# A change to a kernel

A Trainium2 kernel in raw Bass. Each change is traced through the code before it is run; then its result is given, and at the end why.

## The inputs

The reference program's inputs, by name, type and shape:

~~~text
x: float32 [64, 256, 257, 2]
L0_tok_sqrt_eig: float32 [1, 256, 257]
L0_tok_pct: float32 [257, 256, 256]
L0_attn_K: float32 [512, 512]
L0_attn_temperature: float32 [1]
L0_attn_bias: float32 [1]
L0_ffn_W: float32 [7, 160, 160]
L0_ffn_b: float32 [7, 160]
~~~

## The kernel

This version passes the check below. Parts that the changes do not touch are left out, as marked.

~~~python
from contextlib import ExitStack
import math
import numpy as np
import concourse.bass as bass
from concourse import mybir
F32 = mybir.dt.float32
F32R = mybir.dt.float32r
U32 = mybir.dt.uint32
BF16 = mybir.dt.bfloat16
ACT = mybir.ActivationFunctionType
ALU = mybir.AluOpType
AX_X = mybir.AxisListType.X
P = 128
NB, NLAT, MMAX, NLON = 64, 256, 257, 512
TILES = NLAT // P
CH = NLON // P
EPS = 1e-5
GM = 4
GROUPS = (MMAX - 1) // GM
RING1 = 8
SETS = 4
PARTS = GM // 2
LEAD = 20
HELD = 12
FROM = P - HELD * GM // 2
ROW = 40
OUT_LO, OUT_W = 128, 32
FAR = 1048576.0
HALF = NLON // 2
Q = NLON // 4
RE_EVEN, IM_EVEN, RE_ODD, IM_ODD = (0, Q + 1), (Q + 1, 2 * Q), (2 * Q, 3 * Q), (3 * Q, 4 * Q)
DFT_COLS = IM_ODD[1]
MID = 5
WCOLS = 2 * P
TJ = 8
MAGIC = 12582912.0
LAYERS = MID + 1
TOK = TJ * P
STEPS = NB * NLAT // TOK
TILES5 = 5
DVE_HI, ACT_HI = (0, 2, 4), (1, 3)
AHEAD = NB - 5
WEIGHTS = NB - 4
HIGHEST = 3.4028235e38
def wait(eng, sem, value):
    if isinstance(value, int) and value <= 0:
        return
    eng.wait_ge(sem, value)
class OnChip:
    def __init__(self, nc, ctx):
        def sb(name, shape, dt=F32):
            return ctx.enter_context(nc.sbuf_tensor(name, shape, dt))
# ... lines 53 to 60 left out
        self.bias = sb("bias", [P, 1])
        self.rows = sb("rows", [P, TILES])
        self.count_i = sb("count_i", [P, 1], U32)
        self.dc = sb("dc", [NB, NLAT])
        self.rec0 = sb("rec0", [P, 8, ROW])
        self.rec_filled = ctx.enter_context(nc.semaphore("rec_filled"))
        self.hold_at = (nc.sbuf_base + 31) // 32 * 32
        self.hold = sb("hold", [P, HELD * GM, NLAT])
    def add_ffn(self, nc, ctx):
        def sb(name, shape, dt=F32):
            return ctx.enter_context(nc.sbuf_tensor(name, shape, dt))
        self.W5 = sb("W5", [P, MID, P + 32])
        self.W7 = sb("W7", [P, P + 32])
        self.fb = sb("fb", [P, 13])
        self.sel = sb("sel", [64, 2])
        self.iota = sb("iota", [P, 16])
        self.Wf = sb("Wf", [P, MID, WCOLS])
        self.W1f = sb("W1f", [64, 4, P])
def stage1_spectrum(nc, const, xs_in, pct_in, se_in, K_in, FT_in, others, spec):
    with ExitStack() as ctx:
        def sb(name, shape, dt=F32):
            return ctx.enter_context(nc.sbuf_tensor(name, shape, dt))
        def sem(name):
            return ctx.enter_context(nc.semaphore(name))
        xg = sb("xg", [P, RING1, GM * 2, P])
        pg = sb("pg", [P, RING1, GM * 2, NLAT])
        cg = sb("cg", [P, SETS, GM * 2, P])
        se = sb("se", [P, MMAX * 2])
        stage = sb("stage", [P, 2, 2 * GM, NLAT])
        hold = const.hold
# ... lines 91 to 94 left out
        bank = [ctx.enter_context(nc.psum_tensor(f"s1b{i}", [P, 2, NLAT], F32)) for i in range(8)]
        se_loaded = sem("se_loaded")
        top_loaded = sem("top_loaded")
        top_scaled = sem("top_scaled")
        top_summed = sem("top_summed")
        top_kept = sem("top_kept")
        loaded = [sem(f"s1_loaded{i}") for i in range(RING1)]
        scaled = sem("s1_scaled")
        summed = sem("s1_summed")
        copied = sem("s1_copied")
        stored = [sem(f"s1_stored{i}") for i in range(2)]
        const_loaded = sem("const_loaded")
        pe_KF = sem("pe_KF")
        act_KF = sem("act_KF")
        pe_G = sem("pe_G")
        act_Ghi = sem("act_Ghi")
        dve_Glo = sem("dve_Glo")
        block = ctx.enter_context(nc.Block())
        KF_AFTER = {3: 0, 5: 1, 7: 2, 9: 3}
        G_AFTER = {11: 0, 13: 1, 15: 2, 17: 3}
        GLO_AFTER = {14: 0, 16: 1, 18: 2, 19: 3}
        def side(c):
            return bank[6 + c % 2][:, :, :].rearrange("p m w -> p (m w)")
        def groups(eng, group):
            for g in range(LEAD):
                group(g, g % RING1)
            with eng.Fori(LEAD, GROUPS - HELD - RING1 + 1, RING1) as g0:
                for u in range(RING1):
                    group(g0 + u, (LEAD + u) % RING1)
            for g in range(GROUPS - HELD, GROUPS):
                group(g, g % RING1)
        @block.sync
        def _(sp):
            def load(g, b):
                sp.dma_start(xg[:, b], xs_in[:, bass.ds(g * GM * 2, GM * 2), :]).then_inc(loaded[b], 16)
                sp.dma_start(pg[:, b], pct_in[:, bass.ds(g * GM * 2, GM * 2), :]).then_inc(loaded[b], 16)
            sp.dma_start(se[:, :], se_in).then_inc(se_loaded, 16)
            sp.dma_start(x_top, xs_in[:, GROUPS * GM * 2:, :]).then_inc(top_loaded, 16)
            sp.dma_start(p_top, pct_in[:, GROUPS * GM * 2:, :]).then_inc(top_loaded, 16)
            for b in range(RING1):
                load(b, b)
                if b == 1:
                    for dst, src in ((Kf, K_in), (FT, FT_in), *others):
                        sp.dma_start(dst, src).then_inc(const_loaded, 16)
            with nc.sync.Fori(RING1, GROUPS - RING1 + 1, RING1) as g0:
                for b in range(RING1):
                    sp.wait_ge(summed, g0 * PARTS + (b - RING1 + 1) * PARTS)
                    load(g0 + b, b)
        @block.vector
        def _(dve):
            def se_view(g):
                v = se[:, bass.ds(g * GM * 2, GM * 2)]
                return v.unsqueeze(2).to_broadcast([P, GM * 2, P])
            def group(g, b):
                if isinstance(g, int):
                    dve.wait_ge(loaded[b], 32 * (g // RING1) + 32)
                else:
                    dve.wait_ge(loaded[b], g * (32 // RING1) + (32 - b * (32 // RING1)))
                wait(dve, summed, (g - SETS + 1) * PARTS)
                nc.vector.tensor_tensor(
                    cg[:, b % SETS], xg[:, b], se_view(g), ALU.mult).then_inc(scaled, 1)
                if isinstance(g, int) and g in GLO_AFTER:
                    c = GLO_AFTER[g]
                    dve.wait_ge(act_Ghi, c + 1)
                    nc.vector.tensor_tensor(const.Glo[:, c], side(c), const.Ghi[:, c].bitcast(F32),
                                            ALU.subtract).then_inc(dve_Glo, 1)
            dve.wait_ge(se_loaded, 16)
            dve.wait_ge(top_loaded, 32)
            nc.vector.tensor_tensor(
                c_top, x_top,
                se[:, GROUPS * GM * 2:].unsqueeze(2).to_broadcast([P, 2, P]), ALU.mult).then_inc(top_scaled, 1)
            nc.vector.memset(const.rec0[:, :, 1:ROW], 0.0).then_inc(const.rec_filled, 1)
            nc.vector.memset(const.rec0[:, :, 0:1], FAR).then_inc(const.rec_filled, 1)
            groups(nc.vector, group)
        @block.tensor
        def _(pe):
            def group(g, b):
                sets = 3 if isinstance(g, int) and g < LEAD else SETS
                at = g % sets if isinstance(g, int) else b % SETS
                pe.wait_ge(scaled, g + 1)
                wait(pe, copied, (g - sets + 1) * PARTS)
                for part in range(PARTS):
                    for m in (2 * part, 2 * part + 1):
                        for h in range(2):
                            last = nc.tensor.matmul(bank[at * PARTS + part][:, m % 2, :],
                                                    cg[:, b % SETS, m * 2 + h, :], pg[:, b, m * 2 + h, :],
                                                    start=(h == 0), stop=(h == 1))
                    last.then_inc(summed, 1)
                if isinstance(g, int) and g in KF_AFTER:
                    c = KF_AFTER[g]
                    if c == 0:
                        pe.wait_ge(const_loaded, 16 * (2 + len(others)))
                        pe.wait_ge(top_kept, 1)
                    wait(pe, act_KF, c - 1)
                    for d in range(CH):
                        last = nc.tensor.matmul(side(c), Kf[:, d, c * P:(c + 1) * P], FT[:, d, :],
                                                start=(d == 0), stop=(d == CH - 1))
                    last.then_inc(pe_KF, 1)
                if isinstance(g, int) and g in G_AFTER:
                    c = G_AFTER[g]
                    pe.wait_ge(act_KF, CH)
                    wait(pe, dve_Glo, c - 1)
                    for e in range(CH):
                        last = nc.tensor.matmul(side(c), KF[:, e, c * P:(c + 1) * P], FT[:, e, :],
                                                start=(e == 0), stop=(e == CH - 1))
                    last.then_inc(pe_G, 1)
                if isinstance(g, int) and g == LEAD - 1:
                    pe.wait_ge(dve_Glo, CH)
                    pe.wait_ge(copied, LEAD * PARTS)
            pe.wait_ge(top_scaled, 1)
            for h in range(2):
                last = nc.tensor.matmul(bank[7][:, 1, :], c_top[:, h, :], p_top[:, h, :],
                                        start=(h == 0), stop=(h == 1))
            last.then_inc(top_summed, 1)
            groups(nc.tensor, group)
        @block.scalar
        def _(act):
            def group(g, b):
                first, lead = isinstance(g, int) and g == 0, isinstance(g, int) and g < LEAD
                held = isinstance(g, int) and g >= GROUPS - HELD
                at = g % 3 if lead else b % SETS
                half, row = (b // 2) % 2, (b % 2) * GM
                act.wait_ge(summed, g * PARTS + 1)
                if b % 2 == 0 and not held:
                    if isinstance(g, int):
                        wait(act, stored[half], 32 * (g // 4))
                    else:
                        act.wait_ge(stored[half], g * 8 - 16 * half)
                for j in range(PARTS):
                    if j > 0:
                        act.wait_ge(summed, g * PARTS + j + 1)
                    if first and j == 0:
                        nc.scalar.copy(const.dc[:, :], bank[0][0:NB, 0, :])
                    if held:
                        to = hold[:, (g - GROUPS + HELD) * GM + 2 * j:(g - GROUPS + HELD) * GM + 2 * j + 2, :]
                    else:
                        to = stage[:, half, row + 2 * j:row + 2 * j + 2, :]
                    nc.scalar.copy(to, bank[at * PARTS + j][:, :, :]).then_inc(copied, 1)
                    if first and j == 0:
                        act.wait_ge(copied, 1)
                        act.wait_ge(top_summed, 1)
                        nc.scalar.copy(stage[0:NB, 0, 0, :], bank[7][0:NB, 1, :]).then_inc(top_kept, 1)
                        act.wait_ge(top_kept, 1)
                if b % 2 == 1 and not held:
                    act.wait_ge(copied, g * PARTS + PARTS)
                    for c in range(2):
                        act.dma_start(spec[:, bass.ds(g * GM + (c * NLAT - GM), 2 * GM), :],
                                      stage[c * NB:(c + 1) * NB, half]).then_inc(stored[half], 16)
                if lead and g in KF_AFTER:
                    c = KF_AFTER[g]
                    act.wait_ge(pe_KF, c + 1)
                    nc.scalar.copy(KF[:, c], side(c)).then_inc(act_KF, 1)
                if lead and g in G_AFTER:
                    c = G_AFTER[g]
                    act.wait_ge(pe_G, c + 1)
                    nc.scalar.copy(const.Ghi[:, c], side(c)).then_inc(act_Ghi, 1)
            groups(nc.scalar, group)
            for half in range(2):
                act.wait_ge(stored[half], 32 * ((GROUPS - HELD) // 4))
def stage2_blocks(nc, const, ffn_consts, spec, recs, rs, out):
    with ExitStack() as ctx:
        def sb(name, shape, dt=F32):
            return ctx.enter_context(nc.sbuf_tensor(name, shape, dt))
        def sem(name):
            return ctx.enter_context(nc.semaphore(name))
# ... lines 260 to 268 left out
        sb("early", [P, 10752])
        def place(name, at, shape, dt=F32):
            return nc.alloc_sbuf_tensor_at(name, shape, dt, offset=at)
        xt = place("xt", early_at, [P, 4, 4, NLAT])
        sphi = place("sphi", early_at + 16384, [P, 2, CH, NLAT], F32R)
        splo = place("splo", early_at + 24576, [P, 2, CH, NLAT], F32R)
# ... lines 275 to 287 left out
        feat = place("feat", held_at + 39424, [P, TJ, 64])
        xin = place("xin", held_at + 41472, [64, TJ * P], F32R)
        y = place("y", held_at + 45568, [P, 512])
        h = sb("h", [P, 4, TILES, NLON])
        hhi = sb("hhi", [P, 2, TILES, NLON], F32R)
        hlo = sb("hlo", [P, 2, TILES, NLON], F32R)
        squares = sb("squares", [P, 2, TILES, NLON])
        keylo = sb("keylo", [P, CH, NLAT], F32R)
        rrow = sb("rrow", [P, 2, NLAT])
        lsc = sb("lsc", [P, TILES, NLAT])
        th = sb("th", [P, TILES, NLAT])
        lg = sb("lg", [P, TILES, NLAT])
        pr = sb("pr", [P, TILES, NLAT])
# ... lines 301 to 334 left out
        ps_dft = [ctx.enter_context(nc.psum_tensor(f"ps_dft{i}", [P, NLON], F32)) for i in range(2)]
        ps_k = [ctx.enter_context(nc.psum_tensor(f"ps_k{i}", [P, NLON], F32)) for i in range(2)]
        ps_av = [ctx.enter_context(nc.psum_tensor(f"ps_av{i}", [P, NLON], F32)) for i in range(2)]
        ps_l = ctx.enter_context(nc.psum_tensor("ps_l", [P, TILES, NLAT], F32))
        ps_pT = ctx.enter_context(nc.psum_tensor("ps_pT", [P, TILES, NLAT], F32))
# ... lines 340 to 344 left out
        consts_set = sem("consts_set")
# ... lines 346 to 349 left out
        dcT_set = sem("dcT_set")
        x_loaded = [sem(f"x_loaded{i}") for i in range(4)]
# ... lines 352 to 360 left out
        act_sphi = sem("act_sphi")
# ... lines 362 to 414 left out
        dve_res = sem("dve_res")
        dve_hot = sem("dve_hot")
        scattered = sem("scattered")
        block = ctx.enter_context(nc.Block())
        FIRST, LAST = -1, NB + 2
        LOOP = (7, NB - 5)
        def settled(eng):
            eng.nop(nofuse=True)
        def slots(eng, slot):
            for i in range(FIRST, LOOP[0]):
                slot(i, i % 4, lambda n: 0 <= n < NB)
            with eng.Fori(LOOP[0], LOOP[1] - 3, 4) as i0:
                for u in range(4):
                    slot(i0 + u, (LOOP[0] + u) % 4, lambda n: True)
            for i in range(LOOP[1], LAST + 1):
                slot(i, i % 4, lambda n: 0 <= n < NB)
        def steps(eng, body, phases=1):
            known = []
            def count_now():
                if not known:
                    eng.wait_ge(count_set, 2)
                    known.append(eng.value_load(const.count_i[0:1, 0:1], min_val=0, max_val=NB * NLAT))
                return known[0]
            body(0, 0, lambda: eng.If(count_now() > TOK))
            count = count_now()
            with eng.Fori(1, STEPS - 1 + phases, phases) as s0:
                for u in range(phases):
                    s = s0 + u
                    with eng.If(count > s * TOK):
                        body(s, (1 + u) % phases, lambda: eng.If(count > (s + 1) * TOK))
        @block.sync
        def _(sp):
            def load(n, k):
                sp.dma_start(xt[:, k].rearrange("p (h q) w -> p h (q w)", h=2),
                             spec[n].rearrange("(h p q) w -> p h (q w)", h=2, q=2)).then_inc(x_loaded[k], 16)
            for n in range(4):
                sp.dma_start(xt[0:FROM, n].rearrange("p (h q) w -> p h (q w)", h=2),
                             spec[n].rearrange("(h p q) w -> p h (q w)", h=2, q=2)[0:FROM]).then_inc(x_loaded[n], 16)
                for c in range(2):
                    sp.dma_start(xt[FROM:P, n, 2 * c:2 * c + 2, :].rearrange("p q w -> p (q w)"),
                                 const.hold[c * NB + n:c * NB + n + 1, :, :].rearrange("o (p q) w -> o p (q w)", q=2)
                                 ).then_inc(x_loaded[n], 16)
            def store_held(j0, j1):
                m0 = NLAT - HELD * GM
                for j in range(j0, j1):
                    for c in range(2):
                        sp.dma_start(spec[4:NB, c * NLAT + m0 + 8 * j:c * NLAT + m0 + 8 * j + 8, :],
                                     const.hold[c * NB + 4:c * NB + NB, 8 * j:8 * j + 8, :]).then_inc(hold_stored, 16)
            def empty_records(q0, q1):
                empty = recs.rearrange("(q p r) w -> q p r w", p=P, r=8)
                for q in range(q0, q1):
                    sp.dma_start(empty[q], const.rec0[:, :, :]).then_inc(rec_emptied, 16)
            store_held(0, 1)
            sp.wait_ge(const.rec_filled, 2)
            def load_records(s, u):
                sp.dma_start(rt[:, u], recs[bass.ds(s * TOK, TOK), :]
                             .rearrange("(p j) w -> p j w", p=P)).then_inc(rec_loaded[u], 16)
            def load_in_range(s, u):
                load_records(nc.s_assert_within(s, 0, STEPS - 1), u)
            def body(s, u, coming):
                with coming():
                    sp.wait_ge(rec_used, s + 1)
                    sp.nop(nofuse=True)
                    load_in_range(s + 1, 1 - u)
            def slot(i, k, has):
                if has(i):
                    sp.wait_ge(pool_rstd1, i + 1)
                    sp.dma_start(rs[i].rearrange("(p t) -> p t", p=P), rstd1[:, k, :]).then_inc(rs_written, 16)
                    wait(sp, dve_scaled, i - 1)
                    sp.wait_ge(rs_written, i * 16 + 16)
                    sp.dma_start(rrow[:, k % 2], rs[i].unsqueeze(0).to_broadcast([P, NLAT])).then_inc(rrow_loaded[k % 2], 16)
                if isinstance(i, int) and 0 <= i < 3:
                    store_held(1 + 2 * i, min(3 + 2 * i, 6))
                if isinstance(i, int) and i == 2:
                    sp.wait_ge(hold_stored, 16 * HELD)
                    for n in range(2):
                        sp.wait_ge(pe_dft, n * 2 + 2)
                        sp.wait_ge(act_sphi, n + 1)
                        sp.wait_ge(dve_splo, n + 1)
                        load(n + 4, n)
                if has(i) and has(i + 4) and not (isinstance(i, int) and i < 2):
                    sp.wait_ge(pe_dft, i * 2 + 2)
                    sp.wait_ge(act_sphi, i + 1)
                    sp.wait_ge(dve_splo, i + 1)
                    load(i + 4, k)
                if isinstance(i, int) and 2 <= i < 7:
                    empty_records((0, 1, 5, 9, 13)[i - 2], (1, 5, 9, 13, 16)[i - 2])
                if isinstance(i, int) and i == LOOP[1]:
                    for dst, src in ffn_consts:
                        sp.dma_start(dst, src).then_inc(ffn_loaded, 16)
                if isinstance(i, int) and i == AHEAD + 3:
                    for r in range(4):
                        sp.wait_ge(rec_sent[r], 32 * ((AHEAD - r + 3) // 4))
                    sp.wait_ge(rec_used, 1)
                    load_records(0, 0)
                if has(i - 2):
                    sp.wait_ge(act_out, (i - 2) * 2 + 2)
                    sp.dma_start(out[i - 2].rearrange("(t p) w -> p t w", p=P),
                                 o[:, k % 2]).then_inc(out_stored[k % 2], 16)
# ... lines 514 to 518 left out
        def _(pe):
            def product3(out_ap, pairs):
                n = len(pairs)
                for j, (whi, wlo, mhi, mlo) in enumerate(pairs):
                    nc.tensor.matmul(out_ap, whi, mhi, start=(j == 0), stop=False)
                    nc.tensor.matmul(out_ap, whi, mlo, start=False, stop=False)
                    last = nc.tensor.matmul(out_ap, wlo, mhi, start=False, stop=(j == n - 1))
                return last
            def keys(i, k):
                pe.wait_ge(act_sphi, i + 1)
                pe.wait_ge(dve_splo, i + 1)
                wait(pe, act_keyhi, i * 2)
                wait(pe, dve_keylo, i * 2)
                for b in range(2):
                    for e in (2 * b, 2 * b + 1):
                        last = product3(ps_k[b][:, (e % 2) * NLAT:(e % 2 + 1) * NLAT],
                                        [(Ghi[:, d, e * P:(e + 1) * P], Glo[:, d, e * P:(e + 1) * P],
                                          sphi[:, k % 2, d, :], splo[:, k % 2, d, :]) for d in range(CH)])
                    last.then_inc(pe_key, 1)
            def probs_T(n):
                pe.wait_ge(act_exp, n * 2 + 2)
                wait(pe, act_pThi, n * 2)
                wait(pe, dve_pTlo, n * 2)
                for t in range(TILES):
                    for s in range(TILES):
                        last = nc.tensor.transpose(ps_pT[:, s, t * P:(t + 1) * P],
                                                   pr[:, t, s * P:(s + 1) * P], ident[:, :])
                last.then_inc(pe_pT, 1)
            def inverse_dft(n, k):
                pe.wait_ge(x_loaded[k], n * 4 + (48 - 4 * k))
                for t in range(TILES):
                    wait(pe, dve_eo, (n - 1) * 4 + 2 * t + 2)
                    for src, cols in ((0, RE_EVEN), (2, IM_EVEN), (1, RE_ODD), (3, IM_ODD)):
                        last = nc.tensor.matmul(ps_dft[t][:, cols[0]:cols[1]], xt[:, k, src, t * P:(t + 1) * P],
                                                dft[:, cols[0]:cols[1]], start=True, stop=True)
                    last.then_inc(pe_dft, 1)
            def rank(n, k):
                pe.wait_ge(pool_mask, n * 4 + 4)
                wait(pe, dve_scaled, n + 3 if not isinstance(n, int) else min(n + 3, NB))
                if isinstance(n, int) and n >= NB - 2:
                    pe.wait_ge(act_pos, n)
                nc.tensor.matmul(ps_l[:, 0, 0:3], trib[:, :], mask3[:, k % 2, :], start=True, stop=False)
                nc.tensor.matmul(ps_l[:, 0, 0:3], ones[:, :], acc3[:, k % 2, :],
                                 start=False, stop=True).then_inc(pe_rank, 1)
            def logits(i, k):
                pe.wait_ge(act_keyhi, i * 2 + 2)
                pe.wait_ge(dve_keylo, i * 2 + 2)
                wait(pe, dve_scaled, i)
                wait(pe, act_pos, i - 2)
                for t in range(TILES):
                    last = product3(ps_l[:, t, :],
                                    [(keyhi[:, e, t * P:(t + 1) * P], keylo[:, e, t * P:(t + 1) * P],
                                      sphi[:, k % 2, e, :], splo[:, k % 2, e, :]) for e in range(CH)])
                last.then_inc(pe_logit, 1)
            def attend(n, k):
                pe.wait_ge(act_pThi, n * 2 + 2)
                pe.wait_ge(dve_pTlo, n * 2 + 2)
                pe.wait_ge(act_hhi, n + 1)
                pe.wait_ge(dve_hlo, n + 1)
                for t in range(TILES):
                    wait(pe, dve_h2, (n - 1) * 2 + t + 1)
                    product3(ps_av[t][:, :],
                             [(pThi[:, s, t * P:(t + 1) * P], pTlo[:, s, t * P:(t + 1) * P],
                               hhi[:, k % 2, s, :], hlo[:, k % 2, s, :]) for s in range(TILES)]).then_inc(pe_av, 1)
            def features_T(s):
                pe.wait_ge(feat_made, s * 5 + 5)
                pe.nop(nofuse=True)
                for j in range(TJ):
                    last = nc.tensor.transpose(ps_x[j // 4][0:64, (j % 4) * P:(j % 4 + 1) * P], feat[:, j, :], ident[:, :])
                last.then_inc(feat_T, 1)
            def first_tile(s, g):
                wait(pe, act_relu, s * (TILES5 * LAYERS) - 4 + g)
                if g < 4:
                    nc.tensor.matmul(ps_main[g][:, :], W1[:, g // 2, :], xin[:, (g % 2) * 512:(g % 2 + 1) * 512],
                                     start=True, stop=True).then_inc(pe_layer, 1)
                else:
                    for a in range(2):
                        last = nc.tensor.matmul(ps_main[4][:, :], W1[:, 2 + a, :], xin[:, a * 512:(a + 1) * 512],
                                                start=(a == 0), stop=(a == 1))
                    last.then_inc(pe_layer, 1)
            def first_layer(s):
                pe.wait_ge(xin_made, s * 2 + 2)
                for g in range(TILES5):
                    first_tile(s, g)
            def layer(s, L, after0=None, after1=None, between=None):
                w, src = L - 1, (L - 1) % 2
                def product(out_ap, cols, g, start, stop):
                    nc.tensor.matmul(out_ap, Whi[:, w, cols], act_hi[:, src, g], start=start, stop=False)
                    nc.tensor.matmul(out_ap, Whi[:, w, cols], act_lo[:, src, g], start=False, stop=False)
                    return nc.tensor.matmul(out_ap, Wlo[:, w, cols], act_hi[:, src, g], start=False, stop=stop)
                def split_ready(g):
                    pe.wait_ge(dve_lo, s * (TILES5 * MID) + (TILES5 * w + g + 1))
                def main(g, start):
                    split_ready(g)
                    return product(ps_main[g][:, :], slice(0, P), g, start, not start)
                def main_from_rest(g, stop):
                    at = slice(32 * g, 32 * g + 32)
                    return nc.tensor.matmul(ps_main[g][:, :], W5[at, w, 0:P], act_f[at, src, 4],
                                            start=not stop, stop=stop)
                def rest_from_main(g):
                    nc.tensor.matmul(ps_main[4][32 * g:32 * g + 32, :], W5[:, w, P:P + 32], act_f[:, src, g],
                                     start=True, stop=False)
                main(0, True)
                if after0 is not None:
                    after0()
                main(1, True)
                if after1 is not None:
                    after1()
                pe.wait_ge(act_relu, s * (TILES5 * LAYERS) + TILES5 * L)
                for g in range(2):
                    main_from_rest(g, True).then_inc(pe_layer, 1)
                for g in range(2, 4):
                    main_from_rest(g, False)
                for g in range(2, 4):
                    main(g, False).then_inc(pe_layer, 1)
                if between is not None:
                    between()
                for g in range(4):
                    rest_from_main(g)
                split_ready(4)
                product(ps_main[4][:, :], slice(P, 2 * P), 4, False, True).then_inc(pe_layer, 1)
            def last_layer(s):
                src = (LAYERS - 1) % 2
                pe.wait_ge(act_relu, s * (TILES5 * LAYERS) + TILES5 * LAYERS)
                for g in range(4):
                    nc.tensor.matmul(ps_y[32 * g:32 * g + 32, :], W7[:, 0:32], act_f[:, src, g],
                                     start=True, stop=False)
                nc.tensor.matmul(ps_y[:, :], W7[:, 32:32 + P], act_f[:, src, 4],
                                 start=False, stop=True).then_inc(pe_y, 1)
            def results_T(s):
                pe.wait_ge(act_y, s + 1)
                for c in range(4):
                    last = nc.tensor.matmul(ps_x[0][:, c * 4:c * 4 + 4], y[:, c * P:(c + 1) * P], ident[:, 0:P:32],
                                            start=True, stop=True)
                last.then_inc(pe_yT, 1)
            def body(s, u, coming):
                opening = isinstance(s, int)
# ... lines 656 to 668 left out
            def after_first():
                pe.wait_ge(dve_h2, 2 * NB - 1)
                first_tile(0, 3)
            def after_second():
                pe.wait_ge(dve_h2, 2 * NB)
                first_tile(0, 4)
            def slot(i, k, has):
                ending = isinstance(i, int) and i >= NB
                if has(i):
                    keys(i, k)
                if has(i - 1):
                    probs_T(i - 1)
                if has(i - 3) and not (ending and i > NB):
                    rank(i - 3, (k + 1) % 4)
                if ending and i == NB:
                    pe.wait_ge(xin_made, 2)
                    pe.wait_ge(dve_eo, 4 * NB)
                    first_tile(0, 0)
                    first_tile(0, 1)
                if has(i + 1):
                    inverse_dft(i + 1, (k + 1) % 4)
                if has(i):
                    logits(i, k)
                if isinstance(i, int) and i == NB - 1:
                    pe.wait_ge(ffn_loaded, 16 * len(ffn_consts))
                    pe.wait_ge(weight_lo, 4)
                    features_T(0)
                if has(i - 1):
                    attend(i - 1, (k + 3) % 4)
                if ending and i == NB + 1:
                    first_tile(0, 2)
                    layer(0, 1, after_first, after_second, lambda: rank(NB - 2, (NB - 2) % 4))
            pe.wait_ge(consts_set, 5)
            for t in range(TILES):
                last = nc.tensor.transpose(ps_l[:, t, 0:NB], const.dc[:, t * P:(t + 1) * P], ident[0:NB, 0:NB])
            last.then_inc(pe_dcT, 1)
            pe.wait_ge(dcT_set, 1)
            slots(nc.tensor, slot)
            steps(nc.tensor, body)
        @block.scalar
        def _(act):
            def round_half(a):
                nc.scalar.copy(xin[:, a * 512:(a + 1) * 512], ps_x[a][0:64, :]).then_inc(xin_made, 1)
            def round_in(s):
                act.wait_ge(feat_T, s + 1)
                for a in range(2):
                    round_half(a)
            def relu(s, L, tiles=range(TILES5)):
                for g in tiles:
                    act.wait_ge(pe_layer, s * (TILES5 * LAYERS) + (TILES5 * L + g + 1))
                    col = (L if g < 4 else 6 + L)
                    nc.scalar.activation(act_f[:, L % 2, g], ps_main[g][:, :], ACT.Relu,
                                         bias=fb[:, col:col + 1]).then_inc(act_relu, 1)
                    if L < LAYERS - 1 and g in ACT_HI:
                        nc.scalar.activation(act_hi[:, L % 2, g], ps_main[g][:, :], ACT.Relu,
                                             bias=fb[:, col:col + 1]).then_inc(act_hi_made, 1)
            def copy_y(s):
                act.wait_ge(pe_y, s + 1)
                nc.scalar.copy(y[:, :], ps_y[:, :]).then_inc(act_y, 1)
            def body(s, u, coming):
                for L in range(2, LAYERS - 1):
# ... lines 730 to 741 left out
            def squares2(n, r2):
                wait(act, pool_rstd2, n - 1)
                wait(act, act_var2, n * 2)
                for t in range(TILES):
                    act.wait_ge(dve_h2, n * 2 + t + 1)
                    nc.scalar.activation(squares[:, 1, t], h2[:, r2, t], ACT.Square, scale=1.0 / math.sqrt(NLON),
                                         accum_out=var2[:, r2, t:t + 1]).then_inc(act_var2, 1)
            def places(n, r2=None):
                r2 = n % 2 if r2 is None else r2
                act.wait_ge(pe_rank, n + 1)
                wait(act, pool_idx, (n - 1) * 3)
                nc.scalar.copy(pos[:, r2, :], ps_l[:, 0, 0:3]).then_inc(act_pos, 1)
# ... lines 754 to 764 left out
            def slot(i, k, has):
                ending = isinstance(i, int) and i >= NB
                if isinstance(i, int) and i == WEIGHTS:
                    act.wait_ge(ffn_loaded, 16 * len(ffn_consts))
                    act.wait_ge(hold_stored, 16 * HELD)
                    nc.scalar.copy(W1h[:, :, :], const.W1f[:, :, :]).then_inc(weight_hi, 1)
                    nc.scalar.copy(Whi[:, :, :], const.Wf[:, :, :]).then_inc(weight_hi, 1)
                if has(i - 1):
                    n, r2 = i - 1, (k + 1) % 2
# ... lines 774 to 783 left out
                if has(i):
                    act.wait_ge(pe_key, i * 2 + 1)
                    wait(act, pe_logit, i)
                    nc.scalar.copy(keyhi[:, 0:2, :].rearrange("p e w -> p (e w)"), ps_k[0][:, :]).then_inc(act_keyhi, 1)
                if has(i + 1):
                    n, k1 = i + 1, (k + 1) % 4
                    act.wait_ge(x_loaded[k1], n * 4 + (48 - 4 * k1))
                    wait(act, pe_logit, n - 1)
                    nc.scalar.copy(sphi[:, k1 % 2], xt[:, k1]).then_inc(act_sphi, 1)
                if has(i):
                    act.wait_ge(pe_key, i * 2 + 2)
                    nc.scalar.copy(keyhi[:, 2:4, :].rearrange("p e w -> p (e w)"), ps_k[1][:, :]).then_inc(act_keyhi, 1)
                if has(i - 1):
                    n = i - 1
                    act.wait_ge(pe_pT, n + 1)
# ... lines 799 to 808 left out
                if has(i + 1):
                    n = i + 1
                    for t in range(TILES):
                        act.wait_ge(pe_dft, n * 2 + t + 1)
                        wait(act, dve_eo, (n - 1) * 4 + 2 * t + 2)
                        nc.scalar.copy(od[:, t, :], ps_dft[t][:, HALF:NLON]).then_inc(act_od, 1)
                if has(i):
                    act.wait_ge(dve_h, i * 3 + 3)
                    wait(act, pe_av, (i - 1) * 2)
                    nc.scalar.copy(hhi[:, k % 2], h[:, k]).then_inc(act_hhi, 1)
                if ending and i == NB + 1:
                    relu(0, 0, range(2, TILES5))
# ... lines 821 to 847 left out
        def _(dve):
# ... lines 849 to 864 left out
            def split_tile(s, L, g):
                if g in DVE_HI:
                    dve.wait_ge(act_relu, s * (TILES5 * LAYERS) + (TILES5 * L + g + 1))
                    nc.vector.tensor_copy(act_hi[:, L % 2, g], act_f[:, L % 2, g]).then_inc(dve_hi, 1)
                    dve.wait_ge(dve_hi, s * (len(DVE_HI) * MID) + (len(DVE_HI) * L + DVE_HI.index(g) + 1))
                else:
                    dve.wait_ge(act_hi_made, s * (len(ACT_HI) * MID) + (len(ACT_HI) * L + ACT_HI.index(g) + 1))
                nc.vector.tensor_tensor(act_lo[:, L % 2, g], act_f[:, L % 2, g],
                                        act_hi[:, L % 2, g].bitcast(F32), ALU.subtract).then_inc(dve_lo, 1)
            def split(s, L):
                for g in range(TILES5):
                    split_tile(s, L, g)
# ... lines 877 to 922 left out
            def mix_tile(n, k, t):
                dve.wait_ge(pe_av, n * 2 + t + 1)
                nc.vector.scalar_tensor_tensor(out=h2[:, k % 2, t], in0=ps_av[t][:, :],
                                               scalar=rsum[:, t:t + 1], in1=h[:, (k + 2) % 4, t],
                                               op0=ALU.mult, op1=ALU.add).then_inc(dve_h2, 1)
            def sums(n, r2):
                dve.wait_ge(act_exp, n * 2 + 2)
                nc.vector.reciprocal(rsum[:, :], ssum[:, r2, :]).then_inc(dve_rsum, 1)
                dve.wait_ge(dve_rsum, n + 1)
                wait(dve, act_out, (n - 1) * 2)
            def scaled_part(n, r2):
                dve.wait_ge(pool_rstd2, n + 1)
                wait(dve, pool_rec, (n - 1) * 4)
                wait(dve, pool_above, n - 1)
                for t in range(TILES):
                    nc.vector.tensor_scalar(x2[:, r2, t, :], h2[:, r2, t, 0:P], rstd2[:, r2, t:t + 1], None,
                                            ALU.mult).then_inc(dve_x2, 1)
            def weighted(n, r2):
                dve.wait_ge(dve_x2, n * 2 + 2)
                wait(dve, dve_v4, n)
                for t in range(TILES):
                    last = nc.vector.scalar_tensor_tensor(out=wb[:, t, :], in0=x2[:, r2, t, 64:128], scalar=0.5,
                                                          in1=w16[:, :], op0=ALU.is_gt, op1=ALU.mult)
                last.then_inc(dve_wb, 1)
            def maxima(n, r2):
                dve.wait_ge(dve_wb, n + 1)
                nc.vector.tensor_reduce(v4[:, r2, :], wb[:, :, :].rearrange("p t (g w) -> p (t g) w", w=16),
                                        AX_X, ALU.max).then_inc(dve_v4, 1)
            def slot(i, k, has):
                ending = isinstance(i, int) and i >= NB
                if isinstance(i, int) and i == WEIGHTS:
                    dve.wait_ge(hold_stored, 16 * HELD)
                    split_weights()
                    nc.vector.memset(feat[:, :, :], 0.0).then_inc(start, 1)
# ... lines 957 to 974 left out
                        keylo[:, 0:2, :].rearrange("p e w -> p (e w)"), ps_k[0][:, :],
                        keyhi[:, 0:2, :].bitcast(F32).rearrange("p e w -> p (e w)"), ALU.subtract).then_inc(dve_keylo, 1)
                if has(i + 1):
                    n, k1 = i + 1, (k + 1) % 4
                    dve.wait_ge(act_sphi, n + 1)
                    wait(dve, pe_logit, n - 1)
                    nc.vector.tensor_tensor(splo[:, k1 % 2], xt[:, k1], sphi[:, k1 % 2].bitcast(F32),
                                            ALU.subtract).then_inc(dve_splo, 1)
                if has(i):
                    dve.wait_ge(act_keyhi, i * 2 + 2)
                    nc.vector.tensor_tensor(
                        keylo[:, 2:4, :].rearrange("p e w -> p (e w)"), ps_k[1][:, :],
                        keyhi[:, 2:4, :].bitcast(F32).rearrange("p e w -> p (e w)"), ALU.subtract).then_inc(dve_keylo, 1)
                if has(i - 1):
# ... lines 989 to 991 left out
                    for s in range(TILES):
                        nc.vector.scalar_tensor_tensor(out=pTlo[:, s, :], in0=ps_pT[:, s, :],
                                                       scalar=rstd1[:, (k + 3) % 4, s:s + 1],
                                                       in1=pThi[:, s, :].bitcast(F32),
                                                       op0=ALU.mult, op1=ALU.subtract).then_inc(dve_pTlo, 1)
                if isinstance(i, int) and i == NB - 1:
                    dve.wait_ge(start, 1)
# ... lines 999 to 1077 left out
            def body(s, u, coming):
                pool.wait_ge(rec_used, s + 2)
                pool.nop(nofuse=True)
                for j in range(TJ):
                    nc.gpsimd.indirect_dma_start(
                        out=out_rows, out_offset=bass.IndirectOffsetOnAxis(ap=dest[:, j:j + 1], axis=0),
                        in_=oc[:, j, :], in_offset=None, bounds_check=NB * NLAT * (NLON // OUT_W) - 1,
                        oob_is_err=False).then_inc(scattered, 16)
                pool.wait_ge(scattered, s * (16 * TJ) + 16 * TJ)
                pool.sem_inc(oc_free, 1)
# ... lines 1088 to 1169 left out
            def slot(i, k, has):
                ending = isinstance(i, int) and i >= NB
                if has(i):
                    pool.wait_ge(act_var1, i * 2 + 2)
                    wait(pool, pool_rstd1, i)
                    settled(pool)
                    nc.gpsimd.tensor_scalar(ve[:, 0, :], var1[:, k % 2, :], EPS, None, ALU.add).then_inc(pool_ve, 1)
                    pool.wait_ge(pool_ve, i + 1 + (max(i - 2, 0) if isinstance(i, int) else i - 2))
                    wait(pool, rs_written, i * 16 - 48)
                    nc.gpsimd.tensor_tensor(rstd1[:, k, :], ve[:, 0, :], mhalf[:, :], ALU.pow).then_inc(pool_rstd1, 1)
                if has(i - 3) and not ending:
                    marks(i - 3, k + 1)
                    fill_record(i - 3, (k + 1) % 4, (k + 1) % 2)
                if has(i - 2) and not ending:
                    root2(i - 2, k % 2)
                if has(i - 3) and not ending:
                    send(i - 3, (k + 1) % 4, (k + 1) % 2)
                if ending and i == NB:
                    n = NB - 3
                    marks(n, n)
                    fill_record(n, n % 4, n % 2)
                    send(n, n % 4, n % 2)
                    for m in (NB - 2, NB - 1):
                        root2(m, m % 2)
                        marks(m, m)
                    for m in (NB - 2, NB - 1):
                        fill_record(m, m % 4, m % 2)
                        send(m, m % 4, m % 2)
# ... lines 1198 to 1206 left out
            def nest(s):
                with nc.gpsimd.If(count > s * TOK):
                    body(s, 0, None)
                    if s + 1 < STEPS:
                        nest(s + 1)
            nest(1)
def build(nc, xs, pct, se, K, FT, temp, bias, W1, Wm, W5, W7, fb, dft, band, w16, row, tri, ident, sel, iota, out):
    ctx = ExitStack()
    with ctx:
        spec = nc.dram_tensor("spec", (NB, 2 * NLAT, NLAT), F32, kind="Internal").ap()
        recs = nc.dram_tensor("recs", (NB * NLAT, ROW), F32, kind="Internal").ap()
        const = OnChip(nc, ctx)
# ... lines 1219 to 1221 left out
        rs = nc.dram_tensor("rs", (NB, NLAT), F32, kind="Internal").ap()
# ... lines 1223 to 1227 left out
def constants():
    p = np.arange(P)[:, None].astype(np.float64)
    dft = np.zeros((P, DFT_COLS))
    def angle(odd, j):
        return 2 * np.pi * np.mod((2 * p + odd) * j[None, :], NLON) / NLON
# ... lines 1233 to 1243 left out
    w16 = np.tile(16.0 - np.arange(16), 4)[None, :].repeat(P, 0)
# ... lines 1245 to 1247 left out
    for at in (0, 32):
# ... lines 1249 to 1254 left out
def inverse_transform():
    d = np.arange(NLON)[:, None].astype(np.float64)
    p = np.arange(P)[None, :].astype(np.float64)
    F = np.zeros((NLON, CH, P))
    for odd in range(2):
        angle = 2 * np.pi * np.mod((2 * p + odd) * d, NLON) / NLON
        F[:, odd] = 2.0 * np.cos(angle)
        F[:, 2 + odd] = -2.0 * np.sin(angle)
    F[:, 0, 0] = np.cos(np.pi * d[:, 0])
    F[:, 2, 0] = 0.0
    return np.ascontiguousarray(F.reshape(CH, P, NLON).transpose(1, 0, 2), dtype=np.float32)
def ffn_layout(W, b):
    T = W.transpose(0, 2, 1)
# ... lines 1268 to 1292 left out
def kernel(**inputs):
# ... lines 1294 to 1300 left out
    K = np.asarray(inputs["L0_attn_K"]).reshape(CH, P, NLON).transpose(1, 0, 2)
# ... lines 1302 to 1306 left out
    for name, a in arrays.items():
        a = np.ascontiguousarray(a)
        sent[f"in_{name}_dram"] = a
        args.append(nc.dram_tensor(f"in_{name}_dram", a.shape, mybir.dt.from_np(a.dtype), kind="ExternalInput").ap())
    args.append(nc.dram_tensor("out_0_dram", (NB, NLAT, NLON), F32, kind="ExternalOutput").ap())
# ... lines 1312 to 1315 left out
~~~

## The check

Each version is built for the chip and then run in the instruction-level simulator with its race detector on. The run must end, and the outputs must be finite and agree with the reference within bounds. A version can fail by a data race, a semaphore race, a deadlock, NaN or inf, wrong values, a read of memory that it has not written, or a refusal by the build. The simulator fills memory that was never written with NaN and refuses most reads of bytes that still belong to an earlier tile. The race detector takes semaphore waits and drains, with what follows from them, as order. Queue order serves between TensorE's matmuls and transposes, except in the row-tile case below; on another engine it does not order a compute instruction's write after an earlier compute instruction's read, whatever the distance. It also counts as data races, when nothing orders them, two engines on one PSUM bank and 32-partition quadrant, reads included; two matmuls from different row tiles of one tiling mode into one bank and quadrant; and two Pool instructions in which different Q7 cores both read or both write the same 16 partitions, the cores being counted from each operand's start partition. A wait on an engine's compute instruction covers its earlier compute instructions. Most reads of SBUF or PSUM bytes last written under another tensor's name are refused, padding included.

## Change 1, to the kernel above

~~~diff
--- before.py
+++ after.py
@@ -64,6 +64,8 @@
         self.dc = sb("dc", [NB, NLAT])
         self.rec0 = sb("rec0", [P, 8, ROW])
         self.rec_filled = ctx.enter_context(nc.semaphore("rec_filled"))
+        self.x0 = sb("x0", [P, 4, NLAT])
+        self.x0_loaded = ctx.enter_context(nc.semaphore("x0_loaded"))
         self.hold_at = (nc.sbuf_base + 31) // 32 * 32
         self.hold = sb("hold", [P, HELD * GM, NLAT])
     def add_ffn(self, nc, ctx):
@@ -113,6 +115,10 @@
         KF_AFTER = {3: 0, 5: 1, 7: 2, 9: 3}
         G_AFTER = {11: 0, 13: 1, 15: 2, 17: 3}
         GLO_AFTER = {14: 0, 16: 1, 18: 2, 19: 3}
+        def first_held(eng, c, m0, m1):
+            eng.dma_start(const.x0[FROM + m0 // 2:FROM + m1 // 2, 2 * c:2 * c + 2, :].rearrange("p q w -> p (q w)"),
+                          hold[c * NB:c * NB + 1, m0:m1, :].rearrange("o (p q) w -> o p (q w)", q=2)
+                          ).then_inc(const.x0_loaded, 16)
         def side(c):
             return bank[6 + c % 2][:, :, :].rearrange("p m w -> p (m w)")
         def groups(eng, group):
@@ -125,6 +131,11 @@
                 group(g, g % RING1)
         @block.sync
         def _(sp):
+            def load_half(g, b, part):
+                at = slice(part * GM, part * GM + GM)
+                first = g * GM * 2 + part * GM
+                sp.dma_start(xg[:, b, at], xs_in[:, first:first + GM, :]).then_inc(loaded[b], 16)
+                sp.dma_start(pg[:, b, at], pct_in[:, first:first + GM, :]).then_inc(loaded[b], 16)
             def load(g, b):
                 sp.dma_start(xg[:, b], xs_in[:, bass.ds(g * GM * 2, GM * 2), :]).then_inc(loaded[b], 16)
                 sp.dma_start(pg[:, b], pct_in[:, bass.ds(g * GM * 2, GM * 2), :]).then_inc(loaded[b], 16)
@@ -136,10 +147,25 @@
                 if b == 1:
                     for dst, src in ((Kf, K_in), (FT, FT_in), *others):
                         sp.dma_start(dst, src).then_inc(const_loaded, 16)
-            with nc.sync.Fori(RING1, GROUPS - RING1 + 1, RING1) as g0:
+            with nc.sync.Fori(RING1, GROUPS - 2 * RING1 + 1, RING1) as g0:
                 for b in range(RING1):
                     sp.wait_ge(summed, g0 * PARTS + (b - RING1 + 1) * PARTS)
                     load(g0 + b, b)
+            for g in range(GROUPS - RING1, GROUPS):
+                sp.wait_ge(summed, (g - RING1 + 1) * PARTS)
+                if g < GROUPS - 1:
+                    load(g, g % RING1)
+                else:
+                    load_half(g, g % RING1, 0)
+                    load_half(g, g % RING1, 1)
+            for half in range(2):
+                sp.wait_ge(stored[half], 32 * ((GROUPS - HELD) // 4))
+            sp.dma_start(const.x0[0:FROM].rearrange("p (h q) w -> p h (q w)", h=2),
+                         spec[0].rearrange("(h p q) w -> p h (q w)", h=2, q=2)[0:FROM]).then_inc(const.x0_loaded, 16)
+            for m0, m1 in ((0, (HELD - 2) * GM), ((HELD - 2) * GM, (HELD - 1) * GM), ((HELD - 1) * GM, HELD * GM)):
+                sp.wait_ge(copied, (GROUPS - HELD) * PARTS + m1 // 2)
+                for c in range(2 if m1 < HELD * GM else 1):
+                    first_held(sp, c, m0, m1)
         @block.vector
         def _(dve):
             def se_view(g):
@@ -151,8 +177,15 @@
                 else:
                     dve.wait_ge(loaded[b], g * (32 // RING1) + (32 - b * (32 // RING1)))
                 wait(dve, summed, (g - SETS + 1) * PARTS)
-                nc.vector.tensor_tensor(
-                    cg[:, b % SETS], xg[:, b], se_view(g), ALU.mult).then_inc(scaled, 1)
+                if isinstance(g, int) and g == GROUPS - 1:
+                    for part in range(PARTS):
+                        dve.wait_ge(loaded[b], 32 * (g // RING1) + 32 + 32 * part)
+                        at = slice(part * GM, part * GM + GM)
+                        nc.vector.tensor_tensor(
+                            cg[:, b % SETS, at], xg[:, b, at], se_view(g)[:, at], ALU.mult).then_inc(scaled, 1)
+                else:
+                    nc.vector.tensor_tensor(
+                        cg[:, b % SETS], xg[:, b], se_view(g), ALU.mult).then_inc(scaled, 1)
                 if isinstance(g, int) and g in GLO_AFTER:
                     c = GLO_AFTER[g]
                     dve.wait_ge(act_Ghi, c + 1)
@@ -174,6 +207,8 @@
                 pe.wait_ge(scaled, g + 1)
                 wait(pe, copied, (g - sets + 1) * PARTS)
                 for part in range(PARTS):
+                    if part > 0 and isinstance(g, int) and g == GROUPS - 1:
+                        pe.wait_ge(scaled, g + 2)
                     for m in (2 * part, 2 * part + 1):
                         for h in range(2):
                             last = nc.tensor.matmul(bank[at * PARTS + part][:, m % 2, :],
@@ -249,6 +284,8 @@
                     act.wait_ge(pe_G, c + 1)
                     nc.scalar.copy(const.Ghi[:, c], side(c)).then_inc(act_Ghi, 1)
             groups(nc.scalar, group)
+            act.wait_ge(copied, GROUPS * PARTS)
+            first_held(act, 1, (HELD - 1) * GM, HELD * GM)
             for half in range(2):
                 act.wait_ge(stored[half], 32 * ((GROUPS - HELD) // 4))
 def stage2_blocks(nc, const, ffn_consts, spec, recs, rs, out):
@@ -291,7 +328,7 @@
         h = sb("h", [P, 4, TILES, NLON])
         hhi = sb("hhi", [P, 2, TILES, NLON], F32R)
         hlo = sb("hlo", [P, 2, TILES, NLON], F32R)
-        squares = sb("squares", [P, 2, TILES, NLON])
+        squares = sb("squares", [P, 2, TILES, NLON], BF16)
         keylo = sb("keylo", [P, CH, NLAT], F32R)
         rrow = sb("rrow", [P, 2, NLAT])
         lsc = sb("lsc", [P, TILES, NLAT])
@@ -418,6 +455,15 @@
         block = ctx.enter_context(nc.Block())
         FIRST, LAST = -1, NB + 2
         LOOP = (7, NB - 5)
+        def spectrum_of(n, k):
+            return const.x0[:, :, :] if isinstance(n, int) and n == 0 else xt[:, k]
+        def wait_spectrum(eng, n, k):
+            if isinstance(n, int) and n == 0:
+                eng.wait_ge(const.x0_loaded, 16 * 7)
+            elif k == 0:
+                eng.wait_ge(x_loaded[0], n * 4)
+            else:
+                eng.wait_ge(x_loaded[k], n * 4 + (48 - 4 * k))
         def settled(eng):
             eng.nop(nofuse=True)
         def slots(eng, slot):
@@ -447,7 +493,7 @@
             def load(n, k):
                 sp.dma_start(xt[:, k].rearrange("p (h q) w -> p h (q w)", h=2),
                              spec[n].rearrange("(h p q) w -> p h (q w)", h=2, q=2)).then_inc(x_loaded[k], 16)
-            for n in range(4):
+            for n in range(1, 4):
                 sp.dma_start(xt[0:FROM, n].rearrange("p (h q) w -> p h (q w)", h=2),
                              spec[n].rearrange("(h p q) w -> p h (q w)", h=2, q=2)[0:FROM]).then_inc(x_loaded[n], 16)
                 for c in range(2):
@@ -545,11 +591,12 @@
                                                    pr[:, t, s * P:(s + 1) * P], ident[:, :])
                 last.then_inc(pe_pT, 1)
             def inverse_dft(n, k):
-                pe.wait_ge(x_loaded[k], n * 4 + (48 - 4 * k))
+                wait_spectrum(pe, n, k)
+                x = spectrum_of(n, k)
                 for t in range(TILES):
                     wait(pe, dve_eo, (n - 1) * 4 + 2 * t + 2)
                     for src, cols in ((0, RE_EVEN), (2, IM_EVEN), (1, RE_ODD), (3, IM_ODD)):
-                        last = nc.tensor.matmul(ps_dft[t][:, cols[0]:cols[1]], xt[:, k, src, t * P:(t + 1) * P],
+                        last = nc.tensor.matmul(ps_dft[t][:, cols[0]:cols[1]], x[:, src, t * P:(t + 1) * P],
                                                 dft[:, cols[0]:cols[1]], start=True, stop=True)
                     last.then_inc(pe_dft, 1)
             def rank(n, k):
@@ -674,6 +721,9 @@
                 first_tile(0, 4)
             def slot(i, k, has):
                 ending = isinstance(i, int) and i >= NB
+                if isinstance(i, int) and i == 0:
+                    pe.wait_ge(consts_set, 5)
+                    pe.wait_ge(dcT_set, 1)
                 if has(i):
                     keys(i, k)
                 if has(i - 1):
@@ -698,11 +748,9 @@
                 if ending and i == NB + 1:
                     first_tile(0, 2)
                     layer(0, 1, after_first, after_second, lambda: rank(NB - 2, (NB - 2) % 4))
-            pe.wait_ge(consts_set, 5)
             for t in range(TILES):
                 last = nc.tensor.transpose(ps_l[:, t, 0:NB], const.dc[:, t * P:(t + 1) * P], ident[0:NB, 0:NB])
             last.then_inc(pe_dcT, 1)
-            pe.wait_ge(dcT_set, 1)
             slots(nc.tensor, slot)
             steps(nc.tensor, body)
         @block.scalar
@@ -787,9 +835,9 @@
                     nc.scalar.copy(keyhi[:, 0:2, :].rearrange("p e w -> p (e w)"), ps_k[0][:, :]).then_inc(act_keyhi, 1)
                 if has(i + 1):
                     n, k1 = i + 1, (k + 1) % 4
-                    act.wait_ge(x_loaded[k1], n * 4 + (48 - 4 * k1))
+                    wait_spectrum(act, n, k1)
                     wait(act, pe_logit, n - 1)
-                    nc.scalar.copy(sphi[:, k1 % 2], xt[:, k1]).then_inc(act_sphi, 1)
+                    nc.scalar.copy(sphi[:, k1 % 2], spectrum_of(n, k1)).then_inc(act_sphi, 1)
                 if has(i):
                     act.wait_ge(pe_key, i * 2 + 2)
                     nc.scalar.copy(keyhi[:, 2:4, :].rearrange("p e w -> p (e w)"), ps_k[1][:, :]).then_inc(act_keyhi, 1)
@@ -978,7 +1026,7 @@
                     n, k1 = i + 1, (k + 1) % 4
                     dve.wait_ge(act_sphi, n + 1)
                     wait(dve, pe_logit, n - 1)
-                    nc.vector.tensor_tensor(splo[:, k1 % 2], xt[:, k1], sphi[:, k1 % 2].bitcast(F32),
+                    nc.vector.tensor_tensor(splo[:, k1 % 2], spectrum_of(n, k1), sphi[:, k1 % 2].bitcast(F32),
                                             ALU.subtract).then_inc(dve_splo, 1)
                 if has(i):
                     dve.wait_ge(act_keyhi, i * 2 + 2)
~~~

### Trace

1. The hunks in order.
- `OnChip`: adds `x0` [P, 4, NLAT] F32 and semaphore `x0_loaded`, before `hold_at` is taken.
- Stage 1: adds `first_held`, a DMA from `hold` to `x0`.
- Sync: adds `load_half`, four DMAs for the last group on `loaded[7]`. The loop is shortened and its last trip unrolled. Tail DMAs into `x0` follow.
- Vector: the last group is scaled in two parts, with two increments of `scaled`.
- Tensor: part 1 of the last group waits for `scaled` at g + 2.
- Scalar: adds a wait on `copied` and one `first_held`.
- Stage 2: `squares` becomes BF16. `spectrum_of` and `wait_spectrum` are added. The `xt` preload drops n = 0. PE, ACT and DVE read `x0` for n = 0.
- Stage 2 PE: the waits on `consts_set` and `dcT_set` move to the start of slot 0.

2. Space. `x0` takes 4 * 256 * 4 = 4096 B per partition. `squares` goes from 2 * 2 * 512 * 4 = 8192 B to 4096 B, so stage 2 is level. Stage 1 grows by 4096 B. Its full total needs lines 53 to 60 and 91 to 94, which are left out, so no total can be formed. `hold_at` is computed after `x0`, so the placed tensors move along with `hold`.

3. Sync loop coverage. GROUPS is 64. `Fori(8, 49, 8)` gives g0 = 8, 16, ..., 48, loading groups 8 to 55. The Python loop loads 56 to 63. Does the ring wait still match? In the loop at g0 = 48, b = 7 the wait is 48*2 + 0 = 96, which is group 47 finished, for loading group 55. At g = 56 the wait is (56 - 7)*2 = 98, which is group 48 finished. At g = 63 it is 112, group 55 finished. Each covers the last reader of its slot in `pg`. PE's wait on `scaled` also puts the Vector read of `xg` before `summed`.

4. Counts on `loaded[7]`. Groups 7, 15, ..., 55 use slot 7: seven loads of 32, giving 224. Group 63 now issues four DMAs of 16: `xg` half 0, `pg` half 0, `xg` half 1, `pg` half 1. The final value is 224 + 64 = 288. Between the two calls `load_half(g, g % RING1, 0)` and `load_half(g, g % RING1, 1)` there is no wait, so all four can be in flight together.

5. The waits on those increments. The head of `group` on Vector runs `dve.wait_ge(loaded[b], 32 * (g // RING1) + 32)`, which is 256. Part 0 repeats it: 32*7 + 32 + 0 = 256. Part 1 waits for 288. The intended meaning of 256 is that both half-0 DMAs have landed. Can other increments meet it? Value 256 needs 32 increments of 1 above 224, and 64 are coming. The half-1 DMAs can supply some of them. The Trainium skill, on why a DMA increments by 16, says that two DMAs in flight sharing one semaphore let a later DMA's early engine completions fill the count, with stale reads observed on trn2. It asks for one semaphore per in-flight slot.

6. Does the shared sync queue order the completions? The Trainium skill's DMA page states that completion is not FIFO per issuing engine and that only the full count proves that the data has landed. All four are queued on `sp`, and nothing on the queue holds the half-1 DMAs back until half 0 has landed. The order is therefore missing.

7. Is this shape already used in the passing lines? Ordinary `load` issues two DMAs per slot and Vector waits for both, at a total that nothing in flight exceeds. The next load of that slot waits on `summed`. `const_loaded`, `hold_stored` and `ffn_loaded` are waited for at their full totals. `rrow_loaded`, `out_stored` and `x_loaded` are split per slot. The 256 wait is thus a new shape: a partial total with further increments unordered after it. The finding stands: different increments can meet the wait for 256. The resulting early read would be `xg[:, 7, 0:4]` by Vector or `pg[:, 7, 0:4]` by PE.

8. `scaled`. Groups 0 to 62 give 63, and group 63 gives 64 and 65. PE waits for g + 1 = 64 for part 0 and g + 2 = 65 for part 1. Both come from one in-order engine. Part 0 writes `cg[:, 3, 0:4]`, read as indices m*2 + h for m = 0, 1. Part 1 covers 4 to 7. These match.

9. The spectrum read into `x0`. `stored[half]` is waited for at 32 * 13 = 416. Groups 0 to 51 make 26 pairs, 13 per half, with two DMAs each: 13 * 32 = 416, the full total. FROM = 128 - 24 = 104, so `[0:FROM]` reads rows m = 0 to 207 of each half, exactly those written by groups 0 to 51.

10. Held pieces. The bounds m1 = 40, 44, 48 give waits 104 + 20 = 124, 126 and 128 on `copied`. Group 61 ends at 124, 62 at 126 and 63 at 128. Destination partitions are 104 to 124, 124 to 126 and 126 to 128. Sync issues 2 + 2 + 1 DMAs of these; ACT issues c = 1 of the last after waiting for `copied` at 128. With the spectrum DMA the count is 1 + 5 + 1 = 7, and `wait_spectrum` waits for `16 * 7`. This is a full total, so mixed completions do no harm here.

11. `x_loaded`. Slot 0 no longer receives 48 for n = 0. Block 4 brings it to 16 and the wait is n * 4 = 16; block 8 waits for 32. Slot 1 has 48 for n = 1, with wait 4 + 44 = 48, and for n = 5 the wait is 20 + 44 = 64. These agree. The load of block 4 into `xt[:, 0]` keeps its waits, and block 0 no longer reads `xt`.

12. Moved PE waits. Slot -1 runs `inverse_dft(0, 0)`, which writes `ps_dft` and not `ps_l`. The first write of `ps_l` after the transposes is `logits(0)` in slot 0, behind `dcT_set`. Stage 1's PE wait covers `const_loaded`, but whether `ident` and `dft` come only from there is in lines left out. That point stays open and is not used.

13. `squares` in BF16. The printed use is the output of an activation with `accum_out` into `var2`. ScalarE computes in FP32 and adds FP32 results into its accumulator, so the narrower output does not alter the sum. Lines left out may use it elsewhere; no fault is shown.

14. Weighing. Counts, ranges and ring waits of the `x0` path agree. The one printed fault is `loaded[7]` at 256, met in stage 1's last group, before any stage 2 change. The missing order exists on every schedule, while a stale value needs unlucky completion timing. A detector of semaphore races should therefore report first that the wait can be met by increments of either half. A data race on `xg` or `pg` is the second possible name for it. The remaining doubt is whether the checker treats same-queue DMA increments as ordered.

Verdict before the run: it fails with a semaphore race (chance of passing: 20 in 100).

### Result

The version failed with a semaphore race.

~~~text
SemaphoreRace: DVE (I-528) waits for semaphore $114 s1_loaded7 >= 256, which can be met by SP (I-260) (incremented it to 240), SP (I-261) (incremented it to 256) and also by SP (I-262) (incremented it to 272), SP (I-263) (incremented it to 288): on hardware the wait may pass after either.
~~~

## Trying a fix

Steps 4 to 7 found this fault. On `s1_loaded7`, I-260 and I-261 (240, 256) are the half-0 pair from SP; I-262 and I-263 (272, 288) are the half-1 pair. The 256 wait of DVE I-528 needs a count that half 1 cannot feed: its own semaphore.

~~~diff
--- before.py
+++ after.py
@@ -107,4 +107,5 @@
         stored = [sem(f"s1_stored{i}") for i in range(2)]
         const_loaded = sem("const_loaded")
+        last_loaded = sem("s1_last_loaded")
         pe_KF = sem("pe_KF")
         act_KF = sem("act_KF")
@@ -135,6 +136,7 @@
                 at = slice(part * GM, part * GM + GM)
                 first = g * GM * 2 + part * GM
-                sp.dma_start(xg[:, b, at], xs_in[:, first:first + GM, :]).then_inc(loaded[b], 16)
-                sp.dma_start(pg[:, b, at], pct_in[:, first:first + GM, :]).then_inc(loaded[b], 16)
+                done = loaded[b] if part == 0 else last_loaded
+                sp.dma_start(xg[:, b, at], xs_in[:, first:first + GM, :]).then_inc(done, 16)
+                sp.dma_start(pg[:, b, at], pct_in[:, first:first + GM, :]).then_inc(done, 16)
             def load(g, b):
                 sp.dma_start(xg[:, b], xs_in[:, bass.ds(g * GM * 2, GM * 2), :]).then_inc(loaded[b], 16)
@@ -180,5 +182,6 @@
                 if isinstance(g, int) and g == GROUPS - 1:
                     for part in range(PARTS):
-                        dve.wait_ge(loaded[b], 32 * (g // RING1) + 32 + 32 * part)
+                        if part > 0:
+                            dve.wait_ge(last_loaded, 32)
                         at = slice(part * GM, part * GM + GM)
                         nc.vector.tensor_tensor(
~~~

`loaded[7]` now ends at 256, all from whole loads and half 0, so the head wait is a full total. `last_loaded` ends at 32, which part 1 awaits before `scaled` reaches 65, so PE's reads of `pg` are covered too. The patch costs one stage 1 semaphore and no SBUF. Remaining risk lies in stage 2, unreached so far: the moved waits on `consts_set`, the BF16 `squares` and the counts for `x0`. The printed counts agree, so passing is likely. Chance of passing: 85 in 100.

The patched version passed the check.

The run confirms that moving half 1 to `last_loaded` is enough: the version, not run on a chip, passes. The patch cures the fault without added order: the four loads still go out together and part 0 may start before half 1 lands. It drops part 0's repeated wait, since the head wait on `loaded[7]` already covers it. It gives up one more semaphore; no other printed place needs mending. The `x0` path and BF16 `squares` passed together, untested singly.

## Why change 1 failed

The deciding rule is the one on the Trainium skill's DMA page: a partial total cannot tell which DMA in flight supplied it. Before the change, each load of a slot was waited for at its full total, and the next load of that slot was held behind `summed`. In group 63 half 1 shared `loaded[7]` with half 0 while both were in flight, so on a chip the half-0 part of `xg` or `pg` could be read before landing.

The trace in hindsight. The forecast was right. Steps 4 to 6 decided it: the counts, the early wait, and the rule that one issuing queue does not order completions. The result settles step 14's doubt: the checker does not take same-queue DMA increments as ordered. Step 2's total, step 12's constants and step 13's other uses of `squares` rested on left-out lines; the pass of the patched version shows no fault in them in the simulator. The data race on `xg` or `pg` that step 14 offered as another name has the same cause, and the patched version lacks it.

To carry over. When one slot's load is split so that a consumer may start on the first part, check that any increment by a later part to the semaphore of that first wait is ordered after the wait, or after the increments that the wait counts. Same-queue DMAs need not complete in issue order, so each part needs its own semaphore or a wait in between.
